# A change to a kernel

A Trainium2 kernel in raw Bass. Each change is traced through the code before it is run; then its result is given, and at the end why.

## The inputs

From the reference program:

~~~python
kernel_name = 'mk_recurrent_d2_jaxref_r8_923da4'
~~~

The reference program's inputs, by name, type and shape:

~~~text
L0_attn_x: float32 [16, 256, 128]
L0_attn_conv_w: float32 [128, 1, 4]
L0_attn_conv_b: float32 [128]
L0_attn_W_r: float32 [128, 128]
L0_attn_b_r: float32 [128]
L0_attn_W_i: float32 [128, 128]
L0_attn_b_i: float32 [128]
L0_attn_log_a: float32 [128]
L0_attn_W_out: float32 [128, 128]
L0_attn_gamma: float32 [128]
L0_ffn_ln1_g: float32 [128]
L0_ffn_ln1_b: float32 [128]
L0_ffn_w_qkv: float32 [128, 384]
L0_ffn_b_qkv: float32 [384]
L0_ffn_w_o: float32 [128, 128]
L0_ffn_b_o: float32 [128]
L0_ffn_ln2_g: float32 [128]
L0_ffn_ln2_b: float32 [128]
L0_ffn_gate_w: float32 [128, 8]
L0_ffn_gate_b: float32 [8]
L0_ffn_W1: float32 [8, 128, 512]
L0_ffn_b1: float32 [8, 512]
L0_ffn_W2: float32 [8, 512, 128]
L0_ffn_b2: float32 [8, 128]
L1_attn_qkv_w: float32 [384, 128]
L1_attn_q_norm_w: float32 [8]
L1_attn_q_norm_b: float32 [8]
L1_attn_k_norm_w: float32 [8]
L1_attn_k_norm_b: float32 [8]
L1_attn_proj_w: float32 [128, 128]
L1_attn_proj_b: float32 [128]
L1_ffn_w_gate: float32 [352, 128]
L1_ffn_w_up: float32 [352, 128]
L1_ffn_w_down: float32 [128, 352]
~~~

## The kernel

This version passes the check below. Parts that the changes do not touch are left out, as marked.

~~~python
from contextlib import ExitStack
import numpy as np
import concourse.bass as bass
from concourse import mybir
F32 = mybir.dt.float32
BF16 = mybir.dt.bfloat16
I32 = mybir.dt.int32
ALU = mybir.AluOpType
ACT = mybir.ActivationFunctionType
AX = mybir.AxisListType
P = 128
D = 128
# ... lines 13 to 16 left out
NT = 4
GROUP = NT * TILE
SEQS = GROUP // L
E = 8
# ... lines 21 to 42 left out
ROW = D + E
# ... lines 44 to 51 left out
MORE_COLS = (("before", P), ("centre_d", P), ("wo_t", P), ("iota", P), ("slot", NSLOT), ("row0", NSLOT), ("order", E),
             ("blocks", 32), ("code", 2), ("expert", 1), ("pick", 3))
MORE = {n: sum(w for _, w in MORE_COLS[:i]) for i, (n, _) in enumerate(MORE_COLS)}
NMORE = sum(w for _, w in MORE_COLS)
VECS = ["conv_w0", "conv_w1", "conv_w2", "conv_w3", "conv_b", "b_r", "b_i", "log_a", "ln1_g", "ln1_b",
        "b_q", "b_k", "ln2_g", "ln2_b", "qn_w", "qn_b", "kn_w", "kn_b", "b_o", "b_v"]
# ... lines 58 to 61 left out
ROWS_BC = ["b_o", "gamma", "proj_b"]
ROWI = {n: i for i, n in enumerate(ROWS_BC)}
class Steps:
    def __init__(self, eng, sem, start=0):
        self.eng, self.sem, self.base, self.n = eng, sem, start, 0
    def turn(self, base):
        self.base, self.n = base, 0
    def mark(self, ins):
        self.n += 1
        ins.then_inc(self.sem, 1)
    def sync(self):
        self.eng.wait_ge(self.sem, self.base + self.n)
    def link(self, ins):
        self.mark(ins)
        self.sync()
def tiles(g, n=NT):
    return bass.ds(g * NT, n)
def bc_last(t, n, w):
    return t[:, 0:n].unsqueeze(2).broadcast_to([P, n, w])
class Shared:
# ... lines 82 to 89 left out
    def sb(self, ctx, name, shape, dt=F32):
        return ctx.enter_context(self.nc.sbuf_tensor(self.name(name), shape, dt))
    def ps(self, ctx, name, shape, dt=F32):
        return ctx.enter_context(self.nc.psum_tensor(self.name(name), shape, dt))
    def v(self, name):
        i = VEC[name]
        return self.vec[:, i:i + 1]
    def m(self, name):
        return self.mat[:, MAT[name], :]
    def rowbc(self, name, n):
        return self.row[:, ROWI[name], :].unsqueeze(1).broadcast_to([P, n, D])
def build(nc, x, vecs, b1v, mats, w1, w2, b2, gate_w, rows, gate_b, w4, consts, more, out):
    with ExitStack() as top:
        S = Shared(nc)
        T = x.shape[0]
        S.NG, S.NSEQ, S.NTILE, S.out = T // GROUP, T // L, T // TILE, out
        S.q_scr = [nc.dram_tensor(f"q_scratch{l}", [SLOTS, DK, H, T], BF16).ap() for l in range(2)]
        S.k_scr = [nc.dram_tensor(f"k_scratch{l}", [SLOTS, DK, H, T], BF16).ap() for l in range(2)]
        S.hn_scr = nc.dram_tensor("hn_scratch", [T, D], F32).ap()
        S.w1_dram, S.w2_dram, S.w4_dram = w1, w2, w4
        S.y_scr = nc.dram_tensor("y_scratch", [2 * T, D], F32).ap()
        S.x_all = S.sb(top, "x_all", [P, S.NTILE, D])
        S.y_all = S.sb(top, "y_all", [P, S.NTILE, D])
        S.s_all = S.sb(top, "s_all", [P, S.NTILE, D])
        S.v_all = S.sb(top, "v_all", [P, S.NTILE, H, VW])
        S.ks = [S.sb(top, f"ks{u}", [P, H // 2, L], BF16) for u in range(2)]
        S.qs = [S.sb(top, f"qs{u}", [P, H // 2, L], BF16) for u in range(2)]
        S.neg_max = S.sb(top, "neg_max", [P, 2, 2, H // 2])
        S.max_rest = S.sb(top, "max_rest", [P, 2, 2, H // 4])
        S.max_parts = [S.sb(top, f"max_parts{i}", [P, 2, 2, 3, H // 4], BF16) for i in range(2)]
        S.max_rows = [S.sb(top, f"max_rows{i}", [3 * H // 2, L], BF16) for i in range(2)]
        S.exp_table = S.sb(top, "exp_table", [P, 1])
        S.vec = S.sb(top, "vec", [P, NVEC])
        S.mat = S.sb(top, "mat", [P, len(MATS), D])
        S.row = S.sb(top, "row", [P, len(ROWS_BC), D])
        S.gb_row = S.sb(top, "gb_row", [P, E])
        cst = S.sb(top, "cst", [P, 2, P])
        S.ident, S.center = (cst[:, i, :] for i in range(2))
        S.ident_b = S.sb(top, "ident_b", [P, P], BF16)
        S.m_half = S.sb(top, "m_half", [P, 8])
        S.eps_c = S.sb(top, "eps_c", [P, 1])
        S.quarter = S.sb(top, "quarter", [P, 1])
        S.one = S.sb(top, "one", [P, 1])
        S.cut = S.sb(top, "cut", [P, 1])
        S.hb_r = S.sb(top, "hb_r", [P, 1])
        S.hb_i = S.sb(top, "hb_i", [P, 1])
        S.c4 = S.sb(top, "c4", [P, 1])
        S.wgu_t = S.sb(top, "wgu_t", [P, 2, I2])
        S.wd_t = S.sb(top, "wd_t", [P, 3, D])
        S.stats_ready = S.sem("stats_ready")
        S.both_in = [S.sem("both_in0"), S.sem("both_in1")]
        S.operands_in = [[[S.sem(f"operands_in{layer}{u}{half}") for half in range(2)] for u in range(2)] for layer in range(2)]
        S.rows_in = [[S.sem(f"rows_in{layer}{half}") for half in range(2)] for layer in range(2)]
        S.first_full, S.first_free, S.first_split, S.first_steps = (
            [S.sem(f"{n}{layer}") for layer in range(2)] for n in ("first_full", "first_free", "first_split", "first_steps"))
        S.cst_in, S.w_in, S.mat_in, S.w4_in, S.moe_in = (
            S.sem(n) for n in ("cst_in", "w_in", "mat_in", "w4_in", "moe_in"))
        S.x_in = [S.sem(f"x_in{g}") for g in range(S.NG)]
        with ExitStack() as layer0:
            S.rows = S.sb(layer0, "rows", [P, S.NTILE, ROW])
            S.gw_sb = S.sb(layer0, "gw_sb", [P, E])
            S.gcol = S.sb(layer0, "gcol", [P, E])
            S.gshift = S.sb(layer0, "gshift", [P, E])
# ... lines 153 to 156 left out
            S.more = S.sb(layer0, "more", [P, NMORE])
            S.wo_g, S.xbias_g = S.sb(layer0, "wo_g", [P, ROW]), S.sb(layer0, "xbias_g", [P, E])
# ... lines 159 to 163 left out
            with nc.cleanup_on_exit():
                phase_pre0(S, x, vecs, b1v, mats, b2, gate_w, rows, gate_b, cst, consts, more)
# ... lines 166 to 188 left out
def fp4_round(eng, st, w, m, meanwhile=lambda: None):
    st.mark(eng.tensor_tensor(w, w, m, ALU.add))
# ... lines 191 to 195 left out
def fp4_scale(dve, st, nblk, amax, inv):
    st.link(dve.tensor_scalar(amax[:, 0:nblk], amax[:, 0:nblk], 1.0 / 6.0, 1e-12, ALU.mult, ALU.max))
    st.mark(dve.reciprocal(inv[:, 0:nblk], amax[:, 0:nblk]))
# ... lines 199 to 223 left out
def store_all_parts(sp, S, layer, parts, ready, stored):
    def store(g, u):
        cols = slice(g * GROUP, (g + 1) * GROUP)
        for part in range(3):
            sp.wait_ge(ready[part], g + 1)
            n, at = 3 - part, SLOT_OF[part]
            sp.dma_start(S.k_scr[layer][at:at + n, :, :, cols].rearrange("s d h t -> (d h) s t"),
                         parts[u][:, 1, part, :].unsqueeze(1).broadcast_to([P, n, GROUP])).then_inc(stored[u], 16)
# ... lines 232 to 243 left out
def load_operands(sp, S, layer, b, u, half):
    quarter = H // 4
    cols = bass.ds(b * L, L)
    for scr, dst in ((S.k_scr[layer], S.ks[u]), (S.q_scr[layer], S.qs[u])):
# ... lines 248 to 252 left out
def maximum_product(pe, S, bk, u, h, qt):
    rows = slice(side(h) * SIDE, side(h) * SIDE + PARTS_K)
    return pe.matmul(bk[:, qt * L:(qt + 1) * L], S.qs[u][rows, place(h), qt * P:(qt + 1) * P],
                     S.ks[u][rows, place(h), :], start=True, stop=True)
# ... lines 257 to 259 left out
        last = pe.transpose(turned[:, qt * P:(qt + 1) * P],
                            S.max_parts[half][:, qt].rearrange("p g k h -> p (g k h)"), S.ident_b[:])
    return last
def take_maximum(dve, S, bk, h):
    col = side(h) * (H // 4) + place(h) % (H // 4)
    return dve.tensor_reduce(S.neg_max[:, h // (H // 2), :, col:col + 1],
                             bk[:].rearrange("p (q t) -> p q t", t=L), AX.X, ALU.max, negate=True)
def split_maxima(pool, st, S, half):
    parts = S.max_parts[half]
    maxima = S.neg_max[:, half].rearrange("p q (g i) -> p q g i", g=2)
    ones = S.one[:].unsqueeze(2).unsqueeze(3).broadcast_to([P, 2, 2, H // 4])
    st.link(pool.tensor_tensor(parts[:, :, :, 0, :], maxima, ones, ALU.mult))
    pool.tensor_tensor(S.max_rest[:], maxima, parts[:, :, :, 0, :], ALU.subtract)
    st.link(pool.tensor_tensor(parts[:, :, :, 1, :], maxima, parts[:, :, :, 0, :], ALU.subtract))
    return pool.tensor_tensor(parts[:, :, :, 2, :], S.max_rest[:], parts[:, :, :, 1, :], ALU.subtract)
def queries_with_maxima(sp, S, layer, u, half):
    quarter = H // 4
    for g in range(2):
        at = g * SIDE + PARTS_K
        sp.dma_start(S.qs[u][at:at + 3, half * quarter:(half + 1) * quarter, :],
                     S.max_rows[half][g * 3 * quarter:(g + 1) * 3 * quarter, :]).then_inc(S.rows_in[layer][half], 16)
def first_products(pe, S, layer, banks, uses):
    for i in uses:
        bk, h = banks[i % 2], FIRST[i]
        if i >= 2:
            pe.wait_ge(S.first_free[layer], i - 1)
        if h is None:
            pe.wait_ge(S.first_split[layer], 1)
            last = turn_maxima(pe, S, bk, 0)
        else:
            if h % (H // 2) == 2:
                pe.wait_ge(S.operands_in[layer][0][h // (H // 2)], 64)
            for qt in range(2):
                last = maximum_product(pe, S, bk, 0, h, qt)
        last.then_inc(S.first_full[layer], 1)
def first_maxima(dve, S, layer, banks, uses):
    for i in uses:
        bk, h = banks[i % 2], FIRST[i]
        dve.wait_ge(S.first_full[layer], i + 1)
        if h is None:
            taken = dve.tensor_copy(S.max_rows[0][:], bk[0:3 * H // 2, 0:L // 2].bitcast(BF16))
        else:
            taken = take_maximum(dve, S, bk, h)
        taken.then_inc(S.first_free[layer], 1)
def first_split(pool, S, layer):
    pool.wait_ge(S.first_free[layer], 8)
    split_maxima(pool, Steps(pool, S.first_steps[layer]), S, 0).then_inc(S.first_split[layer], 1)
def first_queries(sp, S, layer):
    sp.wait_ge(S.first_free[layer], 13)
    queries_with_maxima(sp, S, layer, 0, 0)
def parts_free(eng, stored, g, u):
    eng.wait_ge(stored[u], (g - u) * (16 * STORES // 2) + 16)
def phase_pre0(S, x, vecs, b1v, mats, b2, gate_w, rows, gate_b, cst, consts, more):
    nc = S.nc
    NG = S.NG
    with ExitStack() as ctx:
        sb = lambda n, shape, dt=F32: S.sb(ctx, n, shape, dt)
        sem = S.sem
        two = lambda n, shape, dt=F32: [sb(f"{n}{u}", shape, dt) for u in range(2)]
        N_FIRST, N_MORE = 3, 7
        lna, gw = sb("lna", [P, 4]), sb("gw", [P, E])
        b2_in, b2_rest = sb("b2_in", [3 * E, D]), sb("b2_rest", [3 * E, D])
        b2_part = [sb(f"b2_part{i}", [3 * E, D], BF16) for i in range(3)]
        stats = sb("stats", [P, NT, 6])
        mv, ve, vr = two("mv", [P, NT, 2]), two("ve", [P, NT]), two("vr", [P, NT])
        rstd_x, rstd_h = two("rstd_x", [P, NT]), two("rstd_h", [P, NT])
        xn, hn, h1_t = two("xn", [P, NT, D]), sb("hn", [P, NT, D]), two("h1_t", [P, GROUP])
        parts, rest = two("parts", [P, 2, 3, GROUP], BF16), two("rest", [P, 2, GROUP])
        p_xn, p_hn, p_v, p_g = (S.ps(ctx, n, [P, 512]) for n in ("p_xn", "p_hn", "p_v", "p_g"))
        p_q, p_k = ([S.ps(ctx, f"{n}{u}", [P, 512]) for u in range(2)] for n in ("p_q", "p_k"))
        steps_dve, steps_pool = sem("steps_dve"), sem("steps_pool")
        names = ("var_ready", "rstd_x_ready", "rstd_h_ready", "xn_ready", "xn_turned", "xnt_ready", "xn_kept", "hn_ready",
                 "hn_turned", "ht_ready", "gates_in", "gates_kept", "qkv_done", "part1_ready", "rest_ready",
                 "part2_ready", "parts_ready", "v_kept")
        (var_ready, rstd_x_ready, rstd_h_ready, xn_ready, xn_turned, xnt_ready, xn_kept, hn_ready, hn_turned, ht_ready,
# ... lines 335 to 347 stand in the diff
            return slice(g * NT, (g + 1) * NT)
        def xn_t(g):
            return S.s_all[:, now(g), :].rearrange("p n c -> p (n c)")
        @block.sync
        def _(sp):
            x_v = x.rearrange("(t p) c -> p t c", p=P)
            sp.dma_start(cst[:], consts.rearrange("p (i n) -> p i n", n=P)).then_inc(S.cst_in, 16)
            for g in range(NG):
                if g == 2:
                    sp.wait_ge(S.mat_in, 16 * N_MORE)
                sp.dma_start(S.x_all[:, now(g), :], x_v[:, now(g), :]).then_inc(S.x_in[g], 16)
            for u in range(2):
                sp.sem_inc(stored[u], 16)
            sp.wait_ge(ks_set, 2)
            store_all_parts(sp, S, 0, parts, (part1_ready, part2_ready, parts_ready), stored)
        @block.gpsimd
        def _(pool):
            st = Steps(pool, steps_pool)
            def scales(g):
                u = g % 2
                pool.wait_ge(var_ready, g + 1)
                if g >= 2:
                    pool.wait_ge(xn_ready, g - 1)
                pool.tensor_tensor(rstd_x[u][:], ve[u][:], S.m_half[:, 0:NT], ALU.pow).then_inc(rstd_x_ready, 1)
                pool.wait_ge(rstd_x_ready, g + 1)
                st.link(pool.tensor_tensor(vr[u][:], rstd_x[u][:], rstd_x[u][:], ALU.mult))
                st.link(pool.tensor_tensor(vr[u][:], vr[u][:], mv[u][:, :, 1], ALU.mult))
                st.link(pool.tensor_tensor(vr[u][:], vr[u][:], S.eps_c[:].broadcast_to([P, NT]), ALU.add))
                if g >= 2:
                    pool.wait_ge(hn_ready, g - 1)
                pool.tensor_tensor(rstd_h[u][:], vr[u][:], S.m_half[:, 0:NT], ALU.pow).then_inc(rstd_h_ready, 1)
            def keep_xn(g):
                pool.wait_ge(xn_ready, g + 1)
                pool.tensor_tensor(S.rows[:, now(g), 0:D], xn[g % 2][:], S.rowbc("b_o", NT), ALU.add).then_inc(xn_kept, 1)
            def third_part(g):
                u = g % 2
                pool.wait_ge(part2_ready, g + 1)
                pool.tensor_tensor(parts[u][:, :, 2, :], rest[u][:], parts[u][:, :, 1, :], ALU.subtract
                                   ).then_inc(parts_ready, 1)
            pool.memset(S.m_half[:], -0.5).then_inc(small_set, 1)
            pool.memset(S.eps_c[:], EPS).then_inc(small_set, 1)
            pool.memset(S.quarter[:], 0.25).then_inc(small_set, 1)
            pool.memset(S.one[:], 1.0).then_inc(small_set, 1)
            pool.memset(S.cut[:], -ROUNDER)
            pool.memset(S.ones_b[:], 1.0).then_inc(small_set, 1)
            pool.memset(S.v_all[:], 1.0).then_inc(v_set, 1)
# ... lines 394 to 405 stand in the diff
                    first_split(pool, S, 0)
                if t >= 1:
                    third_part(t - 1)
        @block.vector
        def _(dve):
            st = Steps(dve, steps_dve)
            def statistics(g):
                u = g % 2
                dve.wait_ge(S.x_in[g], 16)
                for n in range(NT):
                    last = dve.bn_stats(stats[:, n, :], S.x_all[:, g * NT + n, :])
                st.link(last)
                if g >= 2:
                    dve.wait_ge(rstd_h_ready, g - 1)
                    dve.wait_ge(xn_ready, g - 1)
                for n in range(NT):
                    last = dve.bn_aggr(mv[u][:, n, :], stats[:, n, :])
                st.link(last)
                dve.tensor_scalar(ve[u][:], mv[u][:, :, 1], EPS, None, ALU.add).then_inc(var_ready, 1)
            def normalised(g):
                u = g % 2
                dve.wait_ge(rstd_x_ready, g + 1)
                if g >= 2:
                    dve.wait_ge(xn_turned, g - 1)
                    dve.wait_ge(xn_kept, g - 1)
                    dve.wait_ge(hn_ready, g - 1)
                for n in range(NT):
                    last = dve.tensor_scalar(xn[u][:, n, :], S.x_all[:, g * NT + n, :], mv[u][:, n, 0:1],
                                             rstd_x[u][:, n:n + 1], ALU.subtract, ALU.mult)
                last.then_inc(xn_ready, 1)
            def left_over(g):
                u = g % 2
                dve.wait_ge(part1_ready, g + 1)
                if g >= 2:
                    dve.wait_ge(parts_ready, g - 1)
                for i, (ps, bias) in enumerate(((p_q[u], "b_q"), (p_k[u], "b_k"))):
                    last = dve.scalar_tensor_tensor(rest[u][:, i, :], ps[:], S.v(bias), parts[u][:, i, 0, :],
                                                    ALU.add, ALU.subtract)
                last.then_inc(rest_ready, 1)
            def keep_gates(g):
# ... lines 446 to 472 stand in the diff
                sb2.link(dve.tensor_copy(b2_part[0][:], b2_in[:]))
                sb2.link(dve.tensor_tensor(b2_rest[:], b2_in[:], b2_part[0][:], ALU.subtract))
                sb2.link(dve.tensor_copy(b2_part[1][:], b2_rest[:]))
                sb2.link(dve.tensor_tensor(b2_part[2][:], b2_rest[:], b2_part[1][:], ALU.subtract))
                sb2.link(dve.tensor_scalar(S.b2_parts[:], b2_part[0][:], pick(0), None, ALU.mult))
                sb2.link(dve.scalar_tensor_tensor(S.b2_parts[:], b2_part[1][:], pick(1), S.b2_parts[:], ALU.mult, ALU.add))
                sb2.link(dve.scalar_tensor_tensor(S.b2_parts[:], b2_part[2][:], pick(2), S.b2_parts[:], ALU.mult, ALU.add))
            dve.memset(S.ks[0][:], 1.0).then_inc(ks_set, 1)
            statistics(0)
            statistics(1)
            normalised(0)
            dve.wait_ge(S.w_in, 16 * N_FIRST)
# ... lines 485 to 495 stand in the diff
                        second_bias_parts()
                    if t >= NG - 1:
                        first_maxima(dve, S, 0, (p_xn, p_hn), FIRST_A if t < NG else FIRST_B)
                    left_over(t - 1)
            first_maxima(dve, S, 0, (p_xn, p_hn), FIRST_C)
        @block.scalar
        def _(act):
            def second_norm(g):
                u = g % 2
                act.wait_ge(xn_ready, g + 1)
                act.wait_ge(rstd_h_ready, g + 1)
                if g:
                    act.wait_ge(hn_turned, g)
                for n in range(NT):
                    last = act.activation(hn[:, n, :], xn[u][:, n, :], ACT.Copy, scale=rstd_h[u][:, n:n + 1])
                last.then_inc(hn_ready, 1)
            def turned(g):
                u = g % 2
                act.wait_ge(xn_turned, g + 1)
                act.copy(xn_t(g), p_xn[:]).then_inc(xnt_ready, 1)
                act.wait_ge(hn_turned, g + 1)
                if g >= 2:
                    act.wait_ge(qkv_done, g - 1)
                act.activation(h1_t[u][:], p_hn[:], ACT.Identity, bias=S.v("ln1_b"), scale=S.v("ln1_g")
                               ).then_inc(ht_ready, 1)
            def first_part(g):
                u = g % 2
                act.wait_ge(qkv_done, g + 1)
                parts_free(act, stored, g, u)
                act.activation(parts[u][:, 0, 0, :], p_q[u][:], ACT.Identity, bias=S.v("b_q"))
                act.activation(parts[u][:, 1, 0, :], p_k[u][:], ACT.Identity, bias=S.v("b_k")).then_inc(part1_ready, 1)
                act.copy(S.v_all[:, now(g), :, 0:DK], p_v[:].rearrange("p (n h d) -> p n h d", h=H, d=DK)
                         ).then_inc(v_kept, 1)
            def second_part(g):
                u = g % 2
                act.wait_ge(rest_ready, g + 1)
                act.copy(parts[u][:, :, 1, :], rest[u][:]).then_inc(part2_ready, 1)
            def bcast(ap, n):
                return ap.rearrange("(o n) -> o n", o=1).broadcast_to([P, n])
            act.dma_start(S.vec[:], vecs).then_inc(S.w_in, 16)
            act.dma_start(S.gw_sb[:], gate_w).then_inc(S.w_in, 16)
            act.dma_start(S.more[:], more).then_inc(S.w_in, 16)
            act.dma_start(S.mat[:], mats).then_inc(S.mat_in, 16)
            act.dma_start(S.row[:], bcast(rows, len(ROWS_BC) * D)).then_inc(S.mat_in, 16)
            act.dma_start(S.gb_row[:], bcast(gate_b, E)).then_inc(S.mat_in, 16)
            act.dma_start(S.b1_rows[:], b1v).then_inc(S.mat_in, 16)
            for i in range(3):
                act.dma_start(b2_in[i * E:(i + 1) * E, :], b2).then_inc(S.mat_in, 16)
            sa = Steps(act, steps_act)
            second_norm(0)
            act.wait_ge(S.w_in, 16 * N_FIRST)
            turned(0)
            act.activation(lna[:, 0:1], S.v("log_a"), ACT.Exp, scale=-1.0).then_inc(exp_ready, 1)
            act.wait_ge(S.cst_in, 16)
            sa.mark(act.mul(S.hb_r[:], S.v("b_r"), 0.5))
            sa.mark(act.mul(S.hb_i[:], S.v("b_i"), 0.5))
            act.copy(S.ident_b[:], S.ident).then_inc(ident_ready, 1)
            act.wait_ge(v_set, 1)
            for t in range(NG + 1):
                if t + 1 < NG:
                    second_norm(t + 1)
                if t >= 1:
                    first_part(t - 1)
                if t + 1 < NG:
                    turned(t + 1)
                if t >= 1:
                    second_part(t - 1)
            act.wait_ge(base_ready, 1)
            sa.link(act.activation(lna[:, 3:4], lna[:, 2:3], ACT.Ln))
            sa.mark(act.mul(S.c4[:], lna[:, 3:4], 4.0))
            act.wait_ge(centred, 1)
            act.copy(S.mat[:, MAT["q1"]:MAT["k1"] + 1, :].rearrange("p i c -> p (i c)"), p_v[:, 0:2 * D])
            act.activation(S.exp_table[:], S.one[:], ACT.Exp)
        @block.tensor
        def _(pe):
            def turn_x(g):
                u = g % 2
                pe.wait_ge(xn_ready, g + 1)
                if g:
                    pe.wait_ge(xnt_ready, g)
                for n in range(NT):
                    last = pe.transpose(p_xn[:, n * P:(n + 1) * P], xn[u][:, n, :], S.ident)
                last.then_inc(xn_turned, 1)
            def turn_h(g):
                pe.wait_ge(hn_ready, g + 1)
                if g:
                    pe.wait_ge(ht_ready, g)
                for n in range(NT):
                    last = pe.transpose(p_hn[:, n * P:(n + 1) * P], hn[:, n, :], S.ident)
                last.then_inc(hn_turned, 1)
            def gate_columns(g):
                pe.wait_ge(xnt_ready, g + 1)
                if g:
                    pe.wait_ge(gates_kept, g)
                for n in range(NT):
                    last = pe.matmul(p_g[:, n * E:(n + 1) * E], S.s_all[:, g * NT + n, :], S.gcol[:],
                                     start=True, stop=True)
                last.then_inc(gates_in, 1)
            def qkv(g):
                u = g % 2
                pe.wait_ge(ht_ready, g + 1)
                if g >= 2:
                    pe.wait_ge(rest_ready, g - 1)
                pe.matmul(p_q[u][:], S.m("wq"), h1_t[u][:], start=True, stop=True)
                pe.matmul(p_k[u][:], S.m("wk"), h1_t[u][:], start=True, stop=True)
                if g:
                    pe.wait_ge(v_kept, g)
                for n in range(NT):
                    last = pe.matmul(p_v[:, n * D:(n + 1) * D], h1_t[u][:, n * P:(n + 1) * P], S.m("wv"),
                                     start=True, stop=True)
                last.then_inc(qkv_done, 1)
            pe.wait_ge(S.cst_in, 16)
            turn_x(0)
            pe.wait_ge(S.w_in, 16 * N_FIRST)
            pe.wait_ge(gate_scaled, 1)
# ... lines 611 to 628 stand in the diff
                if t + 1 < NG:
# ... lines 630 to 636 stand in the diff
                    first_products(pe, S, 0, (p_xn, p_hn), FIRST_A)
                gate_columns(t)
                qkv(t)
            first_products(pe, S, 0, (p_xn, p_hn), FIRST_B)
            pe.wait_ge(ident_ready, 1)
            pe.wait_ge(v_kept, NG)
            for i, name in enumerate(("q1", "k1")):
                last = pe.matmul(p_v[:, i * D:(i + 1) * D], S.m(name), S.center, start=True, stop=True)
            last.then_inc(centred, 1)
            first_products(pe, S, 0, (p_xn, p_hn), FIRST_C)
def phase_attention(S, layer):
    nc = S.nc
    NB = S.NSEQ
    HALF = H // 2
    with ExitStack() as ctx:
        sb = lambda n, shape, dt=F32: S.sb(ctx, n, shape, dt)
        sem = S.sem
        ks, qs = S.ks, S.qs
        vs = [sb(f"vs{u}", [P, 2, H, 2 * VW]) for u in range(2)]
        N_BANK, N_PR = 4, 4
        pr = [sb(f"pr{i}", [P, JT, L]) for i in range(N_PR)]
        max_rows = S.max_rows
        o_raw = sb("o_raw", [P, 2, L])
        o_rec, o_n, o_t = sb("o_rec", [P, 2 * 2 * JT, 2]), sb("o_n", [P, 2 * 2 * JT, 2, DK]), sb("o_t", [P, L])
        bank = [S.ps(ctx, f"bank{i}", [P, 512]) for i in range(N_BANK)]
        score = [S.ps(ctx, f"score{i}", [P, 2, L]) for i in range(2)]
        p_o = S.ps(ctx, "p_o", [P, 2, 512])
        operands_in = S.operands_in[layer]
        rows_in = S.rows_in[layer]
        o_set, v_cleared, v_copied = sem("o_set"), sem("v_cleared"), sem("v_copied")
        bank_full, bank_free, pr_free = sem("bank_full"), sem("bank_free"), sem("pr_free")
        score_full, exp_done = sem("score_full"), sem("exp_done")
        steps_split, steps_norm = sem("steps_split"), sem("steps_norm")
        parts_ready = sem("max_parts")
        o_moved, o_turned = sem("o_moved"), sem("o_turned")
        STEPS = 2 * HG
        WP = ROW if layer == 0 else D
        if layer == 0:
            stats, rstd = sb("stats", [P, 2, 6]), sb("rstd", [P, 2])
            mv, ve, x_now = ([sb(f"{n}{u}", [P] + shape) for u in range(2)]
                             for n, shape in (("mv", [2, 2]), ("ve", [2]), ("x_now", [2, ROW])))
            hn = [sb(f"hn{u}", [P, 2, D]) for u in range(2)]
            lg_raw = sb("lg_raw", [P, 2, E])
            stats_done, mv_done, var_ready, rstd_ready, hn_ready, lg_scaled = (
                sem(n) for n in ("stats_done", "mv_done", "var_ready", "rstd_ready", "hn_ready", "lg_scaled"))
            hn_kept = [sem("hn_kept0"), sem("hn_kept1")]
        else:
            NX = GROUP // BLK
            xw, xm = sb("xw", [P, GROUP]), sb("xm", [P, GROUP])
            amax_x, inv_x = sb("amax_x", [P, NX]), sb("inv_x", [P, NX])
            steps_x = sem("steps_x")
        block = ctx.enter_context(nc.Block())
        HALVES = 2 * STEPS
        MOVE0, MOVE1 = 5, 0
        LAG = 1
        NORM = ("divide", "turn", "project")
        AT = {1: [("rows", 1)], 2: [("norm", 0)], 3: [("norm", 1)], 4: [("norm", 2)]}
        BEFORE = {5: [("rows", 0)]}
        def of_next(what):
            return what[0] == "max" or what == ("rows", 0)
        def sequence_of(what, b):
            return b + 1 if of_next(what) else b - 1 if what[0] == "norm" else b
        def plan(s, maxima, norm):
            head = s // 2 * JT + s % 2
            uses = BEFORE.get(s, []) + [("max", head + 2), ("max", head)] + AT.get(s, [])
            return [x for x in uses if (maxima or not of_next(x)) and (norm or x[0] != "norm")]
        SEQ0 = [x for s in range(STEPS) for x in plan(s, True, False)]
        SEQ = [x for s in range(STEPS) for x in plan(s, True, True)]
        TURN = 4
        assert TURN * len(SEQ) % N_BANK == 0
        assert SEQ0[-1] == SEQ[-1] == ("max", H - 3)
        BASE1 = len(SEQ0)
        def base(b, kind):
            return 0 if kind == "start" else BASE1 + (b - 1) * len(SEQ)
        def bank_of(kind, v, i):
# ... lines 712 to 776 left out
        def _(pool):
# ... lines 778 to 783 left out
            st = Steps(pool, steps_split)
# ... lines 785 to 789 left out
            def rows_ready(c):
# ... lines 791 to 799 left out
                pool.tensor_tensor(lg_raw[:], x_now[u][:, :, D:ROW], rstd[:].unsqueeze(2).broadcast_to([P, 2, E]), ALU.mult
# ... lines 801 to 805 left out
                pool.tensor_tensor(S.logits[:, two, :], lg_raw[:], S.gshift[:].unsqueeze(1).broadcast_to([P, 2, E]), ALU.add
# ... lines 807 to 826 left out
        def _(dve):
            sn = Steps(dve, steps_norm)
# ... lines 829 to 840 left out
            def norm(c, u, use, bk, stage):
                dve.wait_ge(bank_full, use + 1)
                if NORM[stage] == "divide":
# ... lines 844 to 846 left out
                    dve.tensor_tensor(o_n[:], heads[:, :, :, 0:DK], o_rec[:].unsqueeze(3).broadcast_to([P, 2 * 2 * JT, 2, DK]),
# ... lines 848 to 859 left out
            def statistics(c, u, x_added):
                dve.wait_ge(bank_free, x_added)
                dve.sem_inc(S.stats_ready, 1)
                for n in range(2):
                    last = dve.bn_stats(stats[:, n, :], x_now[u][:, n, 0:D])
                last.then_inc(stats_done, 1)
# ... lines 866 to 873 left out
            def first_input():
                sx = Steps(dve, steps_x)
# ... lines 876 to 880 left out
            def seq(b, v, kind):
                u = v % 2
                for s, first, uses in steps(kind):
# ... lines 884 to 886 left out
                    if layer == 0 and kind != "start":
                        if s == 5:
                            statistics(b - 1, 1 - u, left(b, kind, ("norm", 2)))
# ... lines 890 to 901 left out
            if layer == 0:
                statistics(NB - 1, 1, base(NB - 1, "last") + len(LAST) + len(NORM) + N_BANK)
# ... lines 904 to 926 left out
        def _(pe):
# ... lines 928 to 930 left out
            def produce(c, u, use, bk, what, stage_before=None):
# ... lines 932 to 952 left out
                else:
                    pe.wait_ge(bank_free, stage_before)
                    for qt in range(2):
                        last = pe.matmul(bk[:, qt * WP:(qt + 1) * WP], o_t[:, qt * P:(qt + 1) * P],
                                         S.wo_g[:] if layer == 0 else S.m("proj"), start=True, stop=True)
                last.then_inc(bank_full, 1)
            def scores(b, u, s, maxima):
# ... lines 960 to 964 left out
                for k in range(2):
# ... lines 966 to 971 left out
                    for j in range(2):
                        h = hg * JT + 2 * k + j
                        rows = slice(side(h) * SIDE, side(h) * SIDE + SCORE_K)
                        scored = pe.matmul(score[k][:, j, :], ks[u][rows, place(h), kt * P:(kt + 1) * P],
# ... lines 976 to 1023 left out
def phase_moe(S):
    nc = S.nc
    N = S.NTILE
    with ExitStack() as ctx:
# ... lines 1028 to 1081 left out
        (gap_ready, exp_ready, sel_ready, counted, slots_matched, rows_matched, tiles_coded, rows_coded, spread, listed,
         indexed, weighed) = (
            sem(n) for n in ("gap_ready", "exp_ready", "sel_ready", "counted", "slots_matched", "rows_matched",
# ... lines 1085 to 1100 left out
        of_tile = lambda t: t[:].unsqueeze(2).broadcast_to([P, N, E])
        of_expert = lambda t: t.unsqueeze(1).broadcast_to([P, N, E])
        const = lambda n, w: S.more[:, MORE[n]:MORE[n] + w]
# ... lines 1104 to 1157 left out
        def _(dve):
            st = Steps(dve, steps)
# ... lines 1160 to 1166 left out
            st.mark(dve.memset(one8[:], 1.0))
            st.link(dve.memset(more_b[:], 1.0))
            st.mark(dve.memset(more_b[:, :, 0:1], 0.0))
# ... lines 1170 to 1178 left out
            st.link(dve.tensor_tensor(above[:], p_cnt.unsqueeze(1).broadcast_to([P, N, E]),
                                      const("blocks", N).unsqueeze(2).broadcast_to([P, N, E]), ALU.is_gt))
# ... lines 1181 to 1193 left out
            for c in range(N // CHUNK):
                now = chunk(c)
                shape = [P, 2, CHUNK, NSLOT]
                dve.tensor_tensor(by_slot[:, :, now, 0, :],
                                  const("row0", NSLOT).unsqueeze(1).unsqueeze(2).broadcast_to(shape),
                                  hi[:, :, now].unsqueeze(3).broadcast_to(shape), ALU.is_equal).then_inc(slots_matched, 1)
                shape = [P, 2, CHUNK, P]
                dve.tensor_tensor(by_row[:, :, now, :], const("iota", P).unsqueeze(1).unsqueeze(2).broadcast_to(shape),
                                  lo[:, :, now].unsqueeze(3).broadcast_to(shape), ALU.is_equal).then_inc(rows_matched, 1)
            per_slot = lambda t: t.unsqueeze(1).broadcast_to([P, NSLOT, E])
            slots = lambda t: t.unsqueeze(2).broadcast_to([P, NSLOT, E])
# ... lines 1205 to 1208 left out
            expert_row = S.more[0:3 * E, MORE["expert"]:MORE["expert"] + 1]
# ... lines 1210 to 1214 left out
            st.mark(dve.tensor_scalar(empty[:], pair[:], 0.0, float(4 * P * N), ALU.is_lt, ALU.mult))
            st.link(dve.tensor_scalar(pair_i[:], pair[:], 0.0, None, ALU.max))
            st.mark(dve.tensor_scalar(token_i[:], pair_i[:], 1, None, ALU.logical_shift_right))
            st.link(dve.tensor_tensor(to_i[:], pair[:], empty[:], ALU.add))
            dve.sem_inc(indexed, 1)
            dve.wait_ge(exp_ready, 1)
# ... lines 1221 to 1235 left out
            sc = Steps(dve, steps_conv)
# ... lines 1237 to 1240 left out
            def convolve_first(g):
# ... lines 1242 to 1246 left out
                sc.mark(tap(g, 1))
# ... lines 1248 to 1275 left out
            def keep_s(g):
# ... lines 1277 to 1280 left out
                for n in range(g * NT, (g + 1) * NT):
                    dve.scalar_tensor_tensor(S.s_all[:, n, :], S.s_all[:, n, :], rms[:, n % NT:n % NT + 1],
                                             S.row[:, ROWI["gamma"], :], ALU.mult, ALU.mult)
            work = {0: convolve_first, 1: convolve_last, 6: gate, 7: clip, 9: scale_input, 10: scan, 16: mean_squares,
                    18: keep_s}
            sw = Steps(dve, steps_w4)
            def round_weights(j):
                if j == 51:
                    dve.wait_ge(S.w4_in, 16)
                    sw.mark(fp4_largest(dve, w4, NWB, w4_amax))
# ... lines 1291 to 1293 left out
                elif j == 53:
                    sw.sync()
                    sw.mark(dve.tensor_scalar(w4_inv, w4_inv, 1.0 - 2.0 ** -24, None, ALU.mult))
                elif j == 54:
                    sw.sync()
                    sw.mark(dve.tensor_tensor(by_block(w4), by_block(w4), bc_last(w4_inv, NWB, BLK), ALU.mult))
                elif j == 57:
# ... lines 1301 to 1303 left out
                    sw.mark(dve.tensor_scalar(w4_m, w4_m, 1.5, 2.0 ** 22, ALU.max, ALU.mult))
                elif j == 61:
                    sw.sync()
                    sw.mark(dve.tensor_tensor(w4, w4, w4_m, ALU.add))
                elif j == 62:
                    sw.sync()
                    sw.mark(dve.tensor_tensor(w4, w4, w4_m, ALU.subtract))
# ... lines 1311 to 1324 left out
        def _(act):
# ... lines 1326 to 1372 left out
            act.activation(ex[:], gap[:], ACT.Exp).then_inc(exp_ready, 1)
            for c in range(N // CHUNK):
# ... lines 1375 to 1379 left out
                for k in range(2):
                    last = act.activation(by_slot[:, k, chunk(c), 0, :], by_slot[:, k, chunk(c), 0, :], ACT.Copy,
                                          scale=S.more[:, MORE["code"] + k:MORE["code"] + k + 1])
# ... lines 1383 to 1399 left out
        def _(pe):
# ... lines 1401 to 1433 left out
            def output(j):
# ... lines 1435 to 1439 left out
                pe.matmul(p_y[j % 2][:, 0:D], of_slot_b[:, j:j + 1].broadcast_to([3 * E, P]), S.b2_parts[:], start=True, stop=False)
# ... lines 1441 to 1490 left out
def phase_update(S):
    nc = S.nc
    NG = S.NG
    with ExitStack() as ctx:
        sb = lambda n, shape, dt=F32: S.sb(ctx, n, shape, dt)
        sem = S.sem
        both, both_in = S.both, S.both_in
# ... lines 1498 to 1509 left out
        names = ("acc_ready", "z_ready", "scaled", "x_ready", "var_ready", "normed", "rstd_ready", "xn_turned", "xt_ready",
                 "qkv_done", "raw_ready", "v_kept", "sq_ready", "head_var_ready", "head_std_ready", "nrm_ready",
                 "nrm_turned", "head_inverted", "nrm_t_ready", "shift_ready", "part1_ready", "rest_ready", "part2_ready", "parts_ready")
        (acc_ready, z_ready, scaled, x_ready, var_ready, normed, rstd_ready, xn_turned, xt_ready, qkv_done, raw_ready,
         v_kept, sq_ready, head_var_ready, head_std_ready, nrm_ready, nrm_turned, head_inverted, nrm_t_ready, shift_ready, part1_ready,
# ... lines 1515 to 1524 left out
        def _(sp):
# ... lines 1526 to 1529 left out
            def store(g):
                u, cols = g % 2, slice(g * GROUP, (g + 1) * GROUP)
                for part in range(3):
                    sp.wait_ge(ready[part], g + 1)
                    n, at = 3 - part, SLOT_OF[part]
                    sp.dma_start(S.k_scr[1][at:at + n, :, :, cols].rearrange("s d h t -> (d h) s t"),
                                 parts[u][:, 1, part, :].unsqueeze(1).broadcast_to([P, n, GROUP])).then_inc(stored[u], 16)
# ... lines 1537 to 1553 left out
        def _(pool):
            st = Steps(pool, steps_pool)
# ... lines 1556 to 1576 left out
        def _(dve):
            st = Steps(dve, steps_dve)
            def k_centre(g):
# ... lines 1580 to 1583 left out
                dve.sem_inc(shift_ready, 1)
# ... lines 1585 to 1632 left out
            def head_norms(g):
# ... lines 1634 to 1636 left out
                for i in K_THEN_Q:
                    by_head = lambda t: t.rearrange("p n (d h) -> p n d h", h=H)
                    dve.tensor_tensor(by_head(nrm[:, :, i, :]), by_head(raw[g % 2][:, :, i * D:(i + 1) * D]),
                                      head_std[:, :, i, :].unsqueeze(2).broadcast_to([P, NT, DK, H]), ALU.mult
                                      ).then_inc(nrm_ready, 1)
            def statistics(g):
                dve.wait_ge(x_ready, g + 1)
                for n in range(NT):
                    last = dve.bn_stats(stats[:, n, :], S.x_all[:, g * NT + n, :])
                st.link(last)
                if g:
                    dve.wait_ge(rstd_ready, g)
                for n in range(NT):
                    last = dve.bn_aggr(mv[:, n, :], stats[:, n, :])
                st.link(last)
                dve.tensor_scalar(ve[:], mv[:, :, 1], EPS, None, ALU.add).then_inc(var_ready, 1)
            def turn(a, b, c, d):
# ... lines 1654 to 1673 left out
                if a is not None:
                    statistics(a)
# ... lines 1676 to 1679 left out
        def _(act):
            def first_part(g):
                u = g % 2
                act.wait_ge(shift_ready, g + 1)
# ... lines 1684 to 1751 left out
        def _(pe):
            def qkv(g):
                pe.wait_ge(normed, g + 1)
                if g:
                    pe.wait_ge(xt_ready, g)
                for n in range(NT):
                    last = pe.transpose(p_x[:, n * P:(n + 1) * P], S.y_all[:, g * NT + n, :], S.ident)
                last.then_inc(xn_turned, 1)
                pe.wait_ge(xt_ready, g + 1)
                if g:
                    pe.wait_ge(v_kept, g)
                w = S.mat[:, MAT["q1"]:MAT["v1"] + 1, :].rearrange("p i c -> p (i c)")
                for n in range(NT):
                    last = pe.matmul(p_qkv[:, n, 0:3 * D], xn_t[:, n * P:(n + 1) * P], w, start=True, stop=True)
                last.then_inc(qkv_done, 1)
# ... lines 1767 to 1774 left out
            def turn(a, b, c, d):
                if b is not None:
                    qkv(b)
# ... lines 1778 to 1785 left out
def phase_ffn1(S):
    nc = S.nc
    NG = S.NG
    with ExitStack() as ctx:
# ... lines 1790 to 1799 left out
        p_gate, p_up = (S.ps(ctx, n, [P, 2, 512]) for n in ("p_gate", "p_up"))
# ... lines 1801 to 1845 left out
        def _(dve):
            sx, sh = Steps(dve, steps_x), Steps(dve, steps_h)
# ... lines 1848 to 1853 left out
            def largest_input(g):
                if g > 1:
                    sx.sync()
                sx.mark(fp4_largest(dve, source(g), NX, amax_x))
            def scale_input(g):
# ... lines 1859 to 1861 left out
                sx.mark(dve.tensor_scalar(inv_x[:], inv_x[:], 1.0 - 2.0 ** -24, None, ALU.mult))
# ... lines 1863 to 1866 left out
            def round_input(g):
# ... lines 1868 to 1870 left out
                sx.mark(fp4_value(dve, xw[:], NX, amax_x, source(g)))
                sx.sync()
                dve.sem_inc(xq_ready, 1)
            def turn(g, first, last):
# ... lines 1875 to 1881 left out
                sh.mark(fp4_largest(dve, hv[:], NH, amax_h[g % 2]))
# ... lines 1883 to 1922 left out
        def _(act):
# ... lines 1924 to 1926 left out
            def silu(g, i):
                act.wait_ge(gate_full, g * 2 + i + 1)
                act.wait_ge(up_free, g * 2 + i)
                act.activation(pair_cols(hg, i), p_gate[:, :, 0:I2], ACT.Silu).then_inc(gate_ready, 1)
# ... lines 1931 to 1965 left out
        def _(pe):
# ... lines 1967 to 1974 left out
            def gate_up(g, pair):
                for i, (free, dst, full) in enumerate(((gate_ready, p_gate, gate_full), (up_free, p_up, up_full))):
# ... lines 1977 to 2009 left out
def layout(inputs):
# ... lines 2011 to 2018 left out
    vecs = np.stack([cw[:, 0], cw[:, 1], cw[:, 2], cw[:, 3], a[L0 + "conv_b"], a[L0 + "b_r"], a[L0 + "b_i"],
                     a[L0 + "log_a"], a[F0 + "ln1_g"], a[F0 + "ln1_b"], dh(a[F0 + "b_qkv"][0:D]),
                     dh(a[F0 + "b_qkv"][D:2 * D]), a[F0 + "ln2_g"], a[F0 + "ln2_b"], heads(a[L1 + "q_norm_w"]),
                     heads(a[L1 + "q_norm_b"]), heads(a[L1 + "k_norm_w"]), heads(a[L1 + "k_norm_b"]), a[F0 + "b_o"],
# ... lines 2023 to 2036 left out
    rows = np.concatenate([a[F0 + "b_o"], a[L0 + "gamma"], a[L1 + "proj_b"]])
# ... lines 2038 to 2041 left out
    every = lambda t: np.broadcast_to(f32(t), (P, len(t)))
    parts = {
        "before": f32(np.triu(np.ones((P, P)), 1) - 1.0),
        "centre_d": eye - f32(1.0 / D),
        "wo_t": a[F0 + "w_o"].T[:, by_tile],
# ... lines 2047 to 2055 left out
    more = np.concatenate([parts[n] for n, _ in MORE_COLS], axis=1)
    got = dict(x=x, vecs=vecs, b1=b1, mats=mats, w1=w1, w2=w2, b2=a[F0 + "b2"],
               gate_w=a[F0 + "gate_w"], rows=rows, gate_b=a[F0 + "gate_b"],
               w4=w4, consts=consts, more=more)
# ... lines 2060 to 2071 left out
~~~

## The check

Each version is built for the chip and then run in the instruction-level simulator with its race detector on. The run must end, and the outputs must be finite and agree with the reference within bounds. A version can fail by a data race, a semaphore race, a deadlock, NaN or inf, wrong values, a read of memory that it has not written, or a refusal by the build. The simulator fills memory that was never written with NaN and refuses most reads of bytes that still belong to an earlier tile.

## Change 1, to the kernel above

~~~diff
--- before.py
+++ after.py
@@ -335,13 +335,14 @@
          gates_in, gates_kept, qkv_done, part1_ready, rest_ready, part2_ready, parts_ready, v_kept) = (
             sem(n) for n in names)
         stored = [sem("stored0"), sem("stored1")]
-        (small_set, v_set, ks_set, exp_ready, base_ready, ident_ready, gate_scaled, gate_done, gcol_ready, shift_ready, wo_ready,
+        (small_set, v_set, ks_set, exp_ready, base_ready, ident_ready, gate_scaled, gate_done, gcol_ready, wo_ready,
          bias_ready, fold_done, v_folded, row_ready, centred) = (
             sem(n) for n in ("small_set", "v_set", "ks_set", "exp_ready", "base_ready", "ident_ready", "gate_scaled", "gate_done",
-                             "gcol_ready", "shift_ready", "wo_ready", "bias_ready", "fold_done", "v_folded", "row_ready",
+                             "gcol_ready", "wo_ready", "bias_ready", "fold_done", "v_folded", "row_ready",
                              "centred"))
         steps_fold, steps_b2, steps_act = sem("steps_fold"), sem("steps_b2"), sem("steps_act")
-        p_gate = p_g[:, 2 * NT * E:2 * NT * E + 4 * E].rearrange("p (i e) -> p i e", e=E)
+        p_gate = p_g[:, 0:2 * E].rearrange("p (i e) -> p i e", e=E)
+        p_wo = p_q[1][:, 0:2 * E].rearrange("p (i e) -> p i e", e=E)
         p_fold = p_k[1][:, 0:ROW]
         block = ctx.enter_context(nc.Block())
         def now(g):
@@ -394,12 +395,11 @@
             pool.wait_ge(small_set, 5)
             scales(0)
             scales(1)
+            pool.wait_ge(row_ready, 1)
+            keep_xn(0)
             for t in range(NG + 1):
                 if t + 2 < NG:
                     scales(t + 2)
-                if t == 0:
-                    pool.wait_ge(row_ready, 1)
-                    keep_xn(0)
                 if t + 1 < NG:
                     keep_xn(t + 1)
                 if t == NG:
@@ -446,27 +446,27 @@
                 dve.wait_ge(gates_in, g + 1)
                 dve.tensor_tensor(S.rows[:, now(g), D:ROW], p_g[:, 0:NT * E].rearrange("p (n e) -> p n e", e=E),
                                   S.xbias_g[:].unsqueeze(1).broadcast_to([P, NT, E]), ALU.add).then_inc(gates_kept, 1)
+            sf = Steps(dve, steps_fold)
             def fold_gate():
                 dve.wait_ge(gate_done, 1)
                 dve.tensor_copy(S.gcol[:], p_gate[:, 0, :]).then_inc(gcol_ready, 1)
                 dve.wait_ge(S.mat_in, 16 * N_MORE)
-                dve.tensor_tensor(S.gshift[:], p_gate[:, 1, :], S.gb_row[:], ALU.add).then_inc(shift_ready, 1)
+                dve.tensor_tensor(S.gshift[:], p_gate[:, 1, :], S.gb_row[:], ALU.add)
                 dve.tensor_copy(S.wo_g[:, 0:D], S.m("wo")).then_inc(wo_ready, 1)
-                sf = Steps(dve, steps_fold)
+                dve.wait_ge(fold_done, 1)
+                dve.tensor_copy(S.wo_g[:, D:ROW], p_wo[:, 0, :]).then_inc(wo_ready, 1)
+                dve.tensor_copy(S.xbias_g[:], p_wo[:, 1, :]).then_inc(bias_ready, 1)
+                dve.wait_ge(v_folded, 1)
+                dve.tensor_tensor(S.row[:, ROWI["b_o"], :], S.row[:, ROWI["b_o"], :], p_fold[:, 0:D], ALU.add
+                                  ).then_inc(row_ready, 1)
+                dve.wait_ge(bias_ready, 1)
+                sf.mark(dve.tensor_tensor(S.xbias_g[:], S.xbias_g[:], p_fold[:, D:ROW], ALU.add))
+            def small_tables():
+                dve.memset(S.ks[1][:], 1.0).then_inc(ks_set, 1)
                 dve.wait_ge(exp_ready, 1)
                 sf.link(dve.tensor_scalar(lna[:, 1:2], lna[:, 0:1], 1.0, None, ALU.add))
                 dve.reciprocal(lna[:, 2:3], lna[:, 1:2]).then_inc(base_ready, 1)
                 dve.tensor_copy(S.before_b[:], S.more[:, MORE["before"]:MORE["before"] + P])
-                dve.memset(S.ks[1][:], 1.0).then_inc(ks_set, 1)
-                dve.wait_ge(fold_done, 1)
-                dve.tensor_copy(S.wo_g[:, D:ROW], p_gate[:, 2, :]).then_inc(wo_ready, 1)
-                dve.tensor_copy(S.xbias_g[:], p_gate[:, 3, :]).then_inc(bias_ready, 1)
-                dve.wait_ge(v_folded, 1)
-                dve.wait_ge(bias_ready, 1)
-                sf.mark(dve.tensor_tensor(S.xbias_g[:], S.xbias_g[:], p_fold[:, D:ROW], ALU.add))
-                dve.tensor_tensor(S.row[:, ROWI["b_o"], :], S.row[:, ROWI["b_o"], :], p_fold[:, 0:D], ALU.add
-                                  ).then_inc(row_ready, 1)
-                sf.sync()
             def second_bias_parts():
                 sb2 = Steps(dve, steps_b2)
                 pick = lambda i: S.more[0:3 * E, MORE["pick"] + i:MORE["pick"] + i + 1]
@@ -485,11 +485,14 @@
             dve.tensor_scalar(gw[:], S.gw_sb[:], S.v("ln2_g"), None, ALU.mult).then_inc(gate_scaled, 1)
             normalised(1)
             fold_gate()
-            for t in range(NG + 1):
-                if 0 < t and t + 1 < NG:
+            statistics(2)
+            for t in range(1, NG + 1):
+                if t + 1 < NG:
                     normalised(t + 1)
                 if t + 2 < NG:
                     statistics(t + 2)
+                if t == 1:
+                    small_tables()
                 if t >= 1:
                     keep_gates(t - 1)
                     if t == 1:
@@ -611,18 +614,16 @@
             pe.matmul(p_gate[:, 0, :], S.more[:, MORE["centre_d"]:MORE["centre_d"] + P], gw[:], start=True, stop=True)
             pe.matmul(p_gate[:, 1, :], S.v("ln2_b").broadcast_to([P, P]), S.gw_sb[:], start=True, stop=True
                       ).then_inc(gate_done, 1)
+            pe.wait_ge(gcol_ready, 1)
+            pe.matmul(p_wo[:, 0, :], S.more[:, MORE["wo_t"]:MORE["wo_t"] + P], S.gcol[:], start=True, stop=True)
+            pe.matmul(p_wo[:, 1, :], S.v("b_o").broadcast_to([P, P]), S.gcol[:], start=True, stop=True
+                      ).then_inc(fold_done, 1)
             turn_h(0)
             pe.wait_ge(S.mat_in, 16 * N_MORE)
+            pe.wait_ge(wo_ready, 2)
+            pe.matmul(p_fold, S.v("b_v").broadcast_to([P, P]), S.wo_g[:], start=True, stop=True).then_inc(v_folded, 1)
             qkv(0)
-            pe.wait_ge(gcol_ready, 1)
-            pe.wait_ge(shift_ready, 1)
-            pe.matmul(p_gate[:, 2, :], S.more[:, MORE["wo_t"]:MORE["wo_t"] + P], S.gcol[:], start=True, stop=True)
-            pe.matmul(p_gate[:, 3, :], S.v("b_o").broadcast_to([P, P]), S.gcol[:], start=True, stop=True
-                      ).then_inc(fold_done, 1)
             turn_x(1)
-            pe.wait_ge(wo_ready, 2)
-            pe.wait_ge(bias_ready, 1)
-            pe.matmul(p_fold, S.v("b_v").broadcast_to([P, P]), S.wo_g[:], start=True, stop=True).then_inc(v_folded, 1)
             turn_h(1)
             gate_columns(0)
             for t in range(1, NG):
@@ -630,7 +631,7 @@
                     turn_x(t + 1)
                     turn_h(t + 1)
                 if t == 1:
-                    pe.wait_ge(row_ready, 1)
+                    pe.wait_ge(steps_fold, 1)
                 if t == NG - 1:
                     pe.wait_ge(xnt_ready, NG)
                     pe.wait_ge(ht_ready, NG)
~~~

### Trace

1. Hunks in order.
   - Declarations: `shift_ready` goes. `p_gate` becomes `p_g[:, 0:2 * E]`, columns 0–15. New `p_wo` is `p_q[1][:, 0:2 * E]`.
   - Pool: the `row_ready` wait and `keep_xn(0)` now come before `scales(2)`.
   - Vector `fold_gate`: `sf` is hoisted; the gshift add has no increment; `p_wo` replaces `p_gate` slots 2 and 3; the row add precedes the xbias add; `sf.sync()` goes. `small_tables` takes the `ks[1]` memset, the lna steps and `before_b`.
   - Vector loop: starts at t=1, with `statistics(2)` in front and `small_tables()` at t=1.
   - Tensor setup: the `p_wo` matmuls come before `turn_h(0)`, `p_fold` before `qkv(0)`; the waits on `shift_ready` and `bias_ready` go.
   - Tensor loop: `row_ready` becomes `steps_fold >= 1`.

2. Names and shapes. With E=8 and NT=4, `p_gate` is [P, 2, 8] and its uses are indices 0 and 1. `p_wo` has the same shape. No printed line of this phase still uses `shift_ready`; `phase_update` makes its own. Both pairs of matmuls use `start=True, stop=True` on disjoint columns. The second clears `has_written` bits for the bank, not data, and nothing accumulates there afterwards, so the first result stands.

3. `p_gate` now overlaps the gate columns. Can `gate_columns(0)`, writing `p_g[:, 0:8]` and up, overwrite the folded values before Vector reads them? The reads are `tensor_copy(S.gcol[:], p_gate[:, 0, :])` and the gshift add on `p_gate[:, 1, :]`. The add has no semaphore, but the next Vector instruction is `tensor_copy(S.wo_g[:, 0:D], S.m("wo")).then_inc(wo_ready, 1)`. The second `wo_ready` increment follows after `fold_done`. Tensor runs `wait_ge(wo_ready, 2)` before `p_fold`, long before `gate_columns(0)`. The Trainium skill's PSUM page calls the Vector queue strict FIFO, and its Vector page says the next operation does not start until the pipe empties. The add's PSUM read is therefore over when a later copy's increment fires. No write meets a read in that bank.

4. `p_wo` in the bank of `p_q[1]`. Tensor writes it after `gcol_ready`, and `fold_done` rides on the second matmul. Vector waits for `fold_done`, reads slot 0 (`wo_ready` 2), then slot 1 (`bias_ready`). Can Tensor touch that bank while slot 1 is read, now that its `bias_ready` wait is gone? After `wo_ready` 2 it writes `p_fold` in `p_k[1]`, then `qkv(0)` writes `p_q[0]`, `p_k[0]` and `p_v`. `turn_x(1)`, `turn_h(1)`, `turn_x(2)` and `turn_h(2)` write `p_xn` and `p_hn`; the gate columns write `p_g`. The next writer of `p_q[1]` is `qkv(1)`, in the t=1 trip behind `pe.wait_ge(steps_fold, 1)`. Each of these tensors is [P, 512] fp32, one whole bank.

5. What meets `steps_fold >= 1`? `sf` begins at 0. The first mark is the xbias add, the last instruction of `fold_gate`; the second is `sf.link` in `small_tables`, later on the same Vector queue. So value 1 means the xbias add is done. It stands after the slot 1 copy, after the row add's read of `p_fold[:, 0:D]`, and itself reads `p_fold[:, D:ROW]`. Thus one wait protects both `p_q[1]` and `p_k[1]` before `qkv(1)`. The two increments share one ordered queue, so neither can stand in for the other.

6. Does xbias survive the same-engine hazards? The Vector page warns that a Vector read after a Vector write needs a wait. The copy into `S.xbias_g` increments `bias_ready`, and `wait_ge(bias_ready, 1)` stands before the in-place add. The add's result is read by `keep_gates(0)`, with `sf.sync()` gone from `fold_gate`. At t=1 the order is `normalised(2)`, `statistics(3)`, `small_tables()`, `keep_gates(0)`. Inside `small_tables`, `sf.link` marks n=2 and waits for 2, which includes mark 1. That closes the removed sync. The same link orders `lna[:, 1:2]` before the reciprocal.

7. Inputs of the moved matmuls. `p_wo` reads `wo_t` and `b_o` from `S.more` and `S.vec`, covered by the earlier `S.w_in` wait, and `S.gcol`, covered by `gcol_ready`. `p_fold` reads all of `S.wo_g`: columns 0–127 at `wo_ready` 1, 128–135 at 2. Row add and gshift read `S.row` and `S.gb_row` after `mat_in` 112, which is four DMAs plus three of `b2_in`. `keep_xn(0)` reads the row after `row_ready`.

8. Deadlock in the setup. Vector in `fold_gate` needs `gate_done`, `fold_done` and `v_folded`. Tensor needs `gate_scaled` (before `normalised(1)`), `gcol_ready`, then `hn_ready` 1 for `turn_h(0)`, then `wo_ready` 2. `hn_ready` 1 comes from `second_norm(0)`, needing only `xn_ready` 1 and `rstd_h_ready` 1, both from before `fold_gate`. `wo_ready` 2 needs `fold_done`, issued before `turn_h(0)`. `qkv(0)` needs `ht_ready` 1 from `turned(0)`, after `hn_turned` 1. The chain has no loop.

9. Pool's earlier wait. Pool now holds `scales(2)` behind `row_ready`. Does `fold_gate` need `scales(2)`? It needs only `scales(0)` and `scales(1)`. Afterwards `statistics(2)` needs `rstd_h_ready` 1 and `xn_ready` 1, and gives `var_ready` 3. `scales(2)` then runs; `normalised(2)` needs `rstd_x_ready` 3, `xn_turned` 1, `xn_kept` 1 and `hn_ready` 1, all reachable. Pool at t=0 then runs `keep_xn(1)`, with `xn_ready` 2 from before `fold_gate`.

10. Loop trips. At t=1 `statistics(3)` needs `rstd_h_ready` 2 and gives `var_ready` 4, so Pool's `scales(3)` proceeds. `small_tables` needs `exp_ready`, which Scalar gives before its loop. `keep_gates(0)` needs `gates_in` 1 from `gate_columns(0)`, which Tensor issues before its loop. Tensor at t=1 waits for `xn_ready` 3 and `hn_ready` 3, then `steps_fold` 1, then `gates_kept` 1. Scalar's `second_norm(2)` needs `xn_ready` 3, `rstd_h_ready` 3 and `hn_turned` 2, the last from `turn_h(1)`. A middle trip t repeats the old order: `normalised(t+1)`, `statistics(t+2)`, `keep_gates(t-1)`. At t=NG only `keep_gates` and the tail run. The old t=0 trip did only `statistics(2)`, which is now written out unguarded; the value of NG depends on `TILE`, which stands in a left-out line, though the `if g == 2` load branch fits more than two groups.

11. The later `ks_set`. Sync waits for 2 after issuing every x load, and `stored` is already at 16 for both buffers, so `first_part(0)` and `first_part(1)` do not need a store. `ks_set` 2 arrives at Vector's t=1, before any instruction that needs a store. The late `before_b` is still within this block.

12. Weighing. No step left a fault. The riskiest new access is `gate_columns(0)` over the folded gate values in `p_g`; `pe.wait_ge(wo_ready, 2)` closes it. Next is `qkv(1)` over `p_wo` and `p_fold`, closed by `pe.wait_ge(steps_fold, 1)`. The forecast is that this version will pass.

Verdict before the run: it passes the check (chance of passing: 90 in 100).

### Result

The version passed the check. It also gave the right result on a Trainium2 chip.

## Why change 1 passed

A near version failed with a data race:

~~~text
PsumBankConflict: PSUM bank conflict (core 0): PE WRITE(p_g_114) and the earlier DVE READ(p_g_114) both use PSUM bank 3, partitions 0-31, and nothing orders them: the earlier instruction is DVE instruction #30 and engine PE is only synchronized with DVE instructions through #29.
Prior Instruction I-343 : DVE TensorTensor wait:S[mat_in_57]>=112 out=[dt.float32@gshift_71_set:[[8, 128], [1, 8]]] in=[dt.float32@p_g_114_set+72:[[512, 128], [1, 8]], dt.float32@gb_row_19_set:[[8, 128], [1, 8]]] op=AluOpType.add 
[cut]
~~~

From that version to this one:

~~~diff
--- before.py
+++ after.py
@@ -342,5 +342,6 @@
                              "centred"))
         steps_fold, steps_b2, steps_act = sem("steps_fold"), sem("steps_b2"), sem("steps_act")
-        p_gate = p_g[:, 2 * NT * E:2 * NT * E + 4 * E].rearrange("p (i e) -> p i e", e=E)
+        p_gate = p_g[:, 0:2 * E].rearrange("p (i e) -> p i e", e=E)
+        p_wo = p_q[1][:, 0:2 * E].rearrange("p (i e) -> p i e", e=E)
         p_fold = p_k[1][:, 0:ROW]
         block = ctx.enter_context(nc.Block())
@@ -454,6 +455,6 @@
                 dve.tensor_copy(S.wo_g[:, 0:D], S.m("wo")).then_inc(wo_ready, 1)
                 dve.wait_ge(fold_done, 1)
-                dve.tensor_copy(S.wo_g[:, D:ROW], p_gate[:, 2, :]).then_inc(wo_ready, 1)
-                dve.tensor_copy(S.xbias_g[:], p_gate[:, 3, :]).then_inc(bias_ready, 1)
+                dve.tensor_copy(S.wo_g[:, D:ROW], p_wo[:, 0, :]).then_inc(wo_ready, 1)
+                dve.tensor_copy(S.xbias_g[:], p_wo[:, 1, :]).then_inc(bias_ready, 1)
                 dve.wait_ge(v_folded, 1)
                 dve.tensor_tensor(S.row[:, ROWI["b_o"], :], S.row[:, ROWI["b_o"], :], p_fold[:, 0:D], ALU.add
@@ -615,6 +616,6 @@
                       ).then_inc(gate_done, 1)
             pe.wait_ge(gcol_ready, 1)
-            pe.matmul(p_gate[:, 2, :], S.more[:, MORE["wo_t"]:MORE["wo_t"] + P], S.gcol[:], start=True, stop=True)
-            pe.matmul(p_gate[:, 3, :], S.v("b_o").broadcast_to([P, P]), S.gcol[:], start=True, stop=True
+            pe.matmul(p_wo[:, 0, :], S.more[:, MORE["wo_t"]:MORE["wo_t"] + P], S.gcol[:], start=True, stop=True)
+            pe.matmul(p_wo[:, 1, :], S.v("b_o").broadcast_to([P, P]), S.gcol[:], start=True, stop=True
                       ).then_inc(fold_done, 1)
             turn_h(0)
~~~

The riskiest place is the unsignalled read `dve.tensor_tensor(S.gshift[:], p_gate[:, 1, :], S.gb_row[:], ALU.add)`. It reads PSUM, and with `shift_ready` gone no semaphore of its own reports its end.

The near version put all four `p_gate` slots in `p_g`. Its message names this add: input `p_g_114_set+72` is 64 + 8, slot 1 of the old layout. A later PE write to the same bank was ordered only through DVE instruction #29, while the add is #30. That write is one of the two matmuls into slots 2 and 3, the only ones into `p_g` between `gcol_ready` and `pe.wait_ge(wo_ready, 2)`: they wait only for `gcol_ready`, which the copy just before the add increments. Disjoint columns do not help, because the PSUM page's collision rule goes by bank and quadrant.

Here those two matmuls write `p_wo`, a view of `p_q[1]`, so after `gcol_ready` Tensor leaves `p_g` alone. Its next write there is `gate_columns(0)`, behind `pe.wait_ge(wo_ready, 2)`. Both `wo_ready` increments ride on Vector copies issued after the add, and the PSUM page gives VectorE a strict FIFO queue. In `p_q[1]` and `p_k[1]`, `pe.wait_ge(steps_fold, 1)` holds `qkv(1)` until the last fold reads are done. The version also gave the right result on a chip.

The trace in hindsight. Step 3 decided it: it found the unsignalled gshift read and closed it with `wait_ge(wo_ready, 2)`. Step 4 supplied the other half, that the `p_wo` writes go to another bank.

Step 11's "before any instruction that needs a store" holds, since `stored` starts at 16 and `parts_free` for g of 0 and 1 asks for 16. Recounted and right: `mat_in` 112 as 7 times 16, and `steps_fold` 1 before 2. One ground of step 3 is too strong: the Vector page adds that a next operation that is not held starts earlier, before the pipe empties, so the conclusion rests on the in-order queue and the run. 

Step 10 left NG open, its value depending on `TILE` in a left-out line; the run settles that the unguarded `statistics(2)` is sound there. It settles the doubts about deadlock in steps 8 to 10 for this build.

To carry over. When a change drops the semaphore of a PSUM read, find the next Tensor write anywhere in that bank and quadrant, and check that its wait, directly or through another engine's wait, covers that read, for example because it is met by that read or by a later compute instruction or drain on the reader's FIFO queue, not by the one before it.
